# A change to a kernel

A Trainium2 kernel in Tile for eight cores. Each change is traced through the code before it is run; then its result is given, and at the end why.

## The inputs

From the reference program:

~~~python
kernel_name = 'mk_adj_resnorm_d2_adj_r2_d65467'
_drawn_inputs = setup_float32
def setup_float32(seed: int=0):
    np.random.seed(seed)
    _w = jnp.asarray
    def _rec_inputs():
        import jax
        import jax.numpy as jnp
        _gk = jax.random.key(0)
        x = -0.000929 + 1 * jax.random.normal(jax.random.fold_in(_gk, 1), (8192, 64), jnp.float32)
        _a = jax.random.bernoulli(jax.random.fold_in(_gk, 2), 0.000976562, (8192, 8192))
        _a = jnp.logical_or(_a, jnp.swapaxes(_a, -1, -2))
        _a = jnp.logical_or(_a, jnp.eye(8192, dtype=bool))
        _af = _a.astype(jnp.float32)
        _af = _af * jax.random.uniform(jax.random.fold_in(_gk, 3), (8192, 8192), jnp.float32, 0.05, 1)
        adj = _af
        return (x, adj)
    x, adj = _rec_inputs()
    def _L0_gnn_setup():
        import jax, jax.numpy as jnp
        import numpy as np
        N = 8192
        IN_C = 64
        OUT_C = 64
        key = jax.random.key(0)
        k1, k2, k3 = jax.random.split(key, 3)
        x = jax.random.normal(k1, (N, IN_C), dtype=jnp.float32)
        adj = jax.random.uniform(k2, (N, N), dtype=jnp.float32)
        scale = jnp.sqrt(6.0 / (IN_C + OUT_C))
        weight = jax.random.uniform(k3, (IN_C, OUT_C), dtype=jnp.float32, minval=-scale, maxval=scale)
        return {'x': x, 'adj': adj, 'weight': weight}
    _L0_gnn_all = _L0_gnn_setup()
    _L0_gnn_in = {k: v for k, v in _L0_gnn_all.items() if k in ('weight',)}
    del _L0_gnn_all
    def _L1_gnn_setup():
        import jax, jax.numpy as jnp
        import numpy as np
        N = 8192
        IN_C = 64
        OUT_C = 64
        key = jax.random.key(0)
        k1, k2, k3 = jax.random.split(key, 3)
        g_data = jax.random.normal(k1, (N, IN_C), dtype=jnp.float32)
        g_adj = jax.random.uniform(k2, (N, N), dtype=jnp.float32)
        bound = 1.44 * np.sqrt(6.0 / (IN_C + OUT_C))
        W = jax.random.uniform(k3, (IN_C, OUT_C), dtype=jnp.float32, minval=-bound, maxval=bound)
        return {'g_data': g_data, 'g_adj': g_adj, 'W': W}
    _L1_gnn_all = _L1_gnn_setup()
    _L1_gnn_in = {k: v for k, v in _L1_gnn_all.items() if k in ('W',)}
    del _L1_gnn_all
    return {'x': x, 'adj': adj, 'L0_gnn_weight': _L0_gnn_in['weight'], 'L1_gnn_W': _L1_gnn_in['W']}
def setup_float32(seed=0):
    import zlib
    import numpy as np
    out = dict(_drawn_inputs(seed))
    spreads = {}
    factors = {}
    for name, (base, spread) in spreads.items():
        noise = np.random.default_rng([zlib.crc32(name.encode()), seed]).standard_normal(out[name].shape)
        drawn = base * np.exp(spread * noise) if base else spread * noise
        out[name] = jnp.asarray(drawn.astype(out[name].dtype))
    for name, factor in factors.items():
        out[name] = (out[name] * factor).astype(out[name].dtype)
    return out
def setup_inputs():
    return {k: jnp.asarray(v).astype(jnp.bfloat16) for k, v in setup_float32(0).items()}
~~~

## The kernel

This version passes the check below.

~~~python
import concourse.bass as bass
import concourse.tile as tile
from concourse import mybir
BF = mybir.dt.bfloat16
F32 = mybir.dt.float32
ALU = mybir.AluOpType
ACT = mybir.ActivationFunctionType
ENG = mybir.EngineType
N, C, P, NCORE, G = 8192, 64, 128, 8, 8
ROWS = N // NCORE
EPS = 1e-5
def input_shard_spec():
    return {"adj": (("core_a", "core_b", "hbm"), None)}
def kernel(tc, ins, outs):
    nc = tc.nc
    x, adj, w0, w1 = ins["x"], ins["adj"], ins["L0_gnn_weight"], ins["L1_gnn_W"]
    out = outs[0]
    groups = [list(range(NCORE))]
    with (
        tc.sbuf_pool(name="big", bufs=1) as big,
        tc.sbuf_pool(name="stage", bufs=6) as stage,
        tc.sbuf_pool(name="small", bufs=2) as small,
        tc.psum_pool(name="pacc", bufs=1) as pacc,
        tc.psum_pool(name="pz", bufs=2) as pz,
        tc.psum_pool(name="pw", bufs=2) as pw,
        tc.collective(
            replica_groups=groups,
            shared_outs=[
                (U := big.tile([P, NCORE, G, C], BF, name="U"))[:],
                (OUT := big.tile([P, NCORE, G, C], BF, name="OUT"))[:],
            ],
            sems=G + 2,
        ) as cc,
    ):
        T = [big.tile([P, 4, 32, P, 2], BF, name=f"T{h}") for h in range(2)]
        V = big.tile([P, NCORE, G, C + 1], BF, name="V")
        xraw = small.tile([P, G, C], BF, name="xraw")
        xown = big.tile([P, G, C + 1], BF, name="xown")
        uown = big.tile([P, G, C], BF, name="uown")
        oown = big.tile([P, G, C], BF, name="oown")
        ub = big.tile([P, G, C], BF, name="ub")
        x1p = big.tile([P, G, C], F32, name="x1p")
        x1 = big.tile([P, G, C], F32, name="x1")
        dinv = big.tile([P, G], F32, name="dinv")
        ident = big.tile([P, P], BF, name="ident")
        w0d = big.tile([P, P], BF, name="w0d")
        w1d = big.tile([C, C], BF, name="w1d")
        epst = big.tile([P, 1], F32, name="epst")
        acc = [pacc.tile([P, 8, C], F32, name=f"acc{q}") for q in range(4)]
        xst = T[1][:, 3, 0:16].rearrange("p k r s -> p (k r s)").rearrange("p (R e) -> p R e", R=NCORE)
        for i in range(2):
            nc.sync.dma_start(
                out=xst[:, 4 * i : 4 * i + 4],
                in_=x[i * (N // 2) : (i + 1) * (N // 2), :].rearrange("(R p g) c -> p R (g c)", R=4, g=G),
            )
        nc.vector.memset(w0d[:], 0.0)
        nc.vector.memset(epst[:], EPS)
        nc.gpsimd.dma_start(out=w0d[0:C, 0:C], in_=w0[:, :])
        nc.gpsimd.dma_start(out=w0d[C:P, C:P], in_=w0[:, :])
        nc.gpsimd.dma_start(out=w1d[:], in_=w1[:, :])
        pid = nc.gpsimd.partition_id()
        nc.gpsimd.dma_start(
            out=xraw[:], in_=x[bass.ds(pid * ROWS, ROWS), :].rearrange("(p g) c -> p g c", g=G)
        )
        nc.gpsimd.memset(ident[:], 0.0)
        nc.gpsimd.affine_select(
            out=ident[:], in_=ident[:], compare_op=ALU.not_equal, fill=1.0, base=0,
            pattern=[[-1, P]], channel_multiplier=1,
        )
        nc.gpsimd.memset(V[:, :, :, C : C + 1], 1.0)
        nc.gpsimd.memset(xown[:, :, C : C + 1], 1.0)
        nc.gpsimd.tensor_copy(out=xown[:, :, 0:C], in_=xraw[:])
        av = adj[:, :].rearrange("(t r g) (B a f) -> g t a r B f", t=4, g=G, B=NCORE, a=4)
        def load_rows(g, t):
            st = stage.tile([P, NCORE, 256], BF, name="st")
            for a in range(4):
                nc.sync.dma_start(out=st[32 * a : 32 * a + 32], in_=av[g, t, a])
            nc.vector.transpose(
                T[g // 4][:, g % 4, :, 32 * t : 32 * t + 32, :].rearrange("p k r s -> p k (r s)").bitcast(F32),
                st[:].rearrange("p B f -> p (B f)").bitcast(F32).rearrange("p (B q b) -> p B b q", q=32, b=4),
            )
        ct = {}
        def cols_dma(g, B, side):
            if B // 2 not in ct:
                ct[B // 2] = stage.tile([P, 2, 4, 256], BF, name="st")
            for a in range(4):
                soft = a == 3 or (a == 2 and B % 2 == 1)
                if soft == side:
                    (nc.gpsimd if soft else nc.sync).dma_start(
                        out=ct[B // 2][32 * a : 32 * a + 32, B % 2],
                        in_=av[g, :, a, :, B].rearrange("t r f -> r t f"),
                    )
        def cols_turn(g, B):
            nc.vector.transpose(
                T[g // 4][:, g % 4, 4 * B : 4 * B + 4].rearrange("p k i s -> p k (i s)").bitcast(F32)
                .rearrange("p k (t r) -> p t k r", t=4),
                ct[B // 2][:, B % 2].rearrange("p t f -> p (t f)").bitcast(F32)
                .rearrange("p (t q b) -> p t b q", q=32, b=4),
            )
        xTt = {}
        def vb_in(q):
            pt = pw.tile([P, 4, P], BF, name="pw")
            xv = xst[:, q].rearrange("p (k e) -> p k e", e=P)
            for k in range(4):
                nc.tensor.transpose(pt[:, k, :], xv[:, k, :], ident[:])
            xTt[q] = small.tile([P, 4, P], BF, name="xT")
            nc.scalar.copy(out=xTt[q][:], in_=pt[:])
        def vb_out(q):
            pv = acc[q % 4]
            for k in range(4):
                nc.tensor.matmul(pv[:, 2 * k : 2 * k + 2, :], xTt[q][:, k, :], w0d[:], start=True, stop=True)
            nc.scalar.copy(out=V[:, q, :, 0:C], in_=pv[:])
        zt = {}
        def l0(g, b0=0, b1=NCORE):
            if b0 == 0:
                zt[g] = pz.tile([P, 512], F32, name="z")
                nc.tensor.matmul(zt[g][:, 0 : C + 1], ident[:], xown[:, g, :], start=True, stop=False)
            for R in range(b0, b1):
                for gk in range(G):
                    nc.tensor.matmul(
                        zt[g][:, 0 : C + 1], T[g // 4][:, g % 4, R * 4 + gk // 2, :, gk % 2], V[:, R, gk, :],
                        start=False, stop=(R == NCORE - 1 and gk == G - 1),
                    )
        lnt = {}
        def ln_a(g):
            z = zt[g]
            st6 = small.tile([P, 6], F32, name="st6")
            mv = small.tile([P, 2], F32, name="mv")
            rs = small.tile([P, 2], F32, name="rs")
            m1 = small.tile([P, 1], F32, name="m1")
            lnt[g] = (mv, rs, m1)
            nc.vector.bn_stats(out=st6[:], in_=z[:, 0:C])
            nc.vector.tensor_scalar(out=rs[:, 1:2], in0=z[:, C : C + 1], scalar1=1e-30, scalar2=None, op0=ALU.max)
            nc.vector.bn_aggr(out=mv[:], in_=st6[:])
            nc.scalar.activation(out=rs[:, 1:2], in_=rs[:, 1:2], func=ACT.Sqrt)
            nc.scalar.activation(out=rs[:, 0:1], in_=mv[:, 1:2], func=ACT.Sqrt, bias=epst[:])
            nc.vector.tensor_scalar(out=m1[:], in0=z[:, C : C + 1], scalar1=0.0, scalar2=None, op0=ALU.is_gt)
        def ln_b(g):
            mv, rs, m1 = lnt[g]
            z = zt[g]
            nb = small.tile([P, 2], F32, name="nb")
            nc.vector.reciprocal(out=rs[:], in_=rs[:])
            if g == G - 1:
                nc.vector.tensor_scalar(
                    out=nb[:, 1:2], in0=rs[:, 0:1], scalar1=rs[:, 1:2], scalar2=m1[:], op0=ALU.mult, op1=ALU.mult
                )
                nc.vector.tensor_scalar(
                    out=ub[:, g, :], in0=z[:, 0:C], scalar1=mv[:, 0:1], scalar2=nb[:, 1:2],
                    op0=ALU.subtract, op1=ALU.mult,
                )
            nc.vector.tensor_tensor(out=dinv[:, g : g + 1], in0=rs[:, 1:2], in1=m1[:], op=ALU.mult)
            nc.vector.tensor_scalar(
                out=nb[:, 0:1], in0=mv[:, 0:1], scalar1=rs[:, 0:1], scalar2=-1.0, op0=ALU.mult, op1=ALU.mult
            )
            if g < G - 1:
                nc.scalar.activation(out=x1[:, g, :], in_=z[:, 0:C], func=ACT.Identity, bias=nb[:, 0:1], scale=rs[:, 0:1])
                nc.scalar.activation(out=ub[:, g, :], in_=x1[:, g, :], func=ACT.Identity, scale=dinv[:, g : g + 1])
        def resid(g):
            if g == G - 1:
                mv, rs, _ = lnt[g]
                nc.vector.tensor_scalar(
                    out=x1[:, g, :], in0=zt[g][:, 0:C], scalar1=mv[:, 0:1], scalar2=rs[:, 0:1],
                    op0=ALU.subtract, op1=ALU.mult,
                )
            nc.gpsimd.tensor_scalar(
                out=x1p[:, g, :], in0=uown[:, g, :], scalar1=dinv[:, g : g + 1], scalar2=None, op0=ALU.mult
            )
            nc.gpsimd.tensor_tensor(out=x1p[:, g, :], in0=x1p[:, g, :], in1=x1[:, g, :], op=ALU.add)
        def broadcast(dst, src, sem):
            inc = cc.remote_dma_broadcast_einops(
                dst.rearrange("p R g c -> p R (g c)"), src.rearrange("p g c -> p (g c)"),
                remote_sem=sem, repeat="R p f -> S p R f",
            )
            cc.wait_inc(sem, inc, acquire=[dst])
        uTt = {}
        def exchange_in(g):
            pt = pw.tile([P, P], BF, name="pw")
            uTt[g] = small.tile([P, P], BF, name="uT")
            nc.tensor.transpose(pt[0:C, :], ub[:, g, :], ident[:])
            nc.scalar.copy(out=uTt[g][0:C, :], in_=pt[0:C, :])
        def exchange_out(g):
            pv = pw.tile([P, P], F32, name="pw")
            nc.tensor.matmul(pv[:, 0:C], uTt[g][0:C, :], w1d[0:C, :], start=True, stop=True)
            nc.scalar.copy(out=uown[:, g, :], in_=pv[:, 0:C])
            broadcast(U[:, :, g : g + 1, :], uown[:, g : g + 1, :], cc.sems[g])
            resid(g)
        started = set()
        def l1(rows, cols, Rs=range(NCORE)):
            for gr in rows:
                q = gr // 2
                for R in Rs:
                    for g in cols:
                        nc.tensor.matmul(
                            acc[q][:, gr % 2, :],
                            T[gr // 4][:, gr % 4, R * 4 + g // 2, :, g % 2],
                            U[:, R, g, :],
                            start=q not in started, stop=False, skip_group_check=True,
                        )
                        started.add(q)
        fin = []
        for h in range(2):
            fin.append({
                "y": big.tile([P, 4, C], F32, name=f"yf{h}"),
                "st6": big.tile([P, 4, 6], F32, name=f"st6f{h}"),
                "mv": big.tile([P, 4, 2], F32, name=f"mvf{h}"),
                "rs": big.tile([P, 4, 1], F32, name=f"rsf{h}"),
                "nm": big.tile([P, 4, 1], F32, name=f"nmf{h}"),
            })
        def fin_y(h, dve):
            y = fin[h]["y"]
            for gl in (0, 1) if dve else (2, 3):
                g = 4 * h + gl
                o = acc[g // 2][:, g % 2, :]
                if dve:
                    nc.vector.scalar_tensor_tensor(
                        out=y[:, gl, :], in0=o, scalar=dinv[:, g : g + 1], in1=x1p[:, g, :], op0=ALU.mult, op1=ALU.add
                    )
                else:
                    nc.scalar.activation(out=y[:, gl, :], in_=o, func=ACT.Identity, scale=dinv[:, g : g + 1])
                    nc.gpsimd.tensor_tensor(out=y[:, gl, :], in0=y[:, gl, :], in1=x1p[:, g, :], op=ALU.add)
        def fin_stats(h, gls):
            for gl in gls:
                nc.vector.bn_stats(out=fin[h]["st6"][:, gl, :], in_=fin[h]["y"][:, gl, :])
        def fin_var(h):
            for gl in range(4):
                nc.vector.bn_aggr(out=fin[h]["mv"][:, gl, :], in_=fin[h]["st6"][:, gl, :])
            nc.scalar.activation(out=fin[h]["rs"][:], in_=fin[h]["mv"][:, :, 1:2], func=ACT.Sqrt, bias=epst[:])
        def fin_norm(h, who):
            y, mv, rs, nm = (fin[h][k] for k in ("y", "mv", "rs", "nm"))
            nc.vector.reciprocal(out=rs[:], in_=rs[:])
            nc.vector.scalar_tensor_tensor(
                out=nm[:], in0=mv[:, :, 0:1], scalar=-1.0, in1=rs[:], op0=ALU.mult, op1=ALU.mult
            )
            for gl in range(4):
                g = 4 * h + gl
                if who[gl] == "A":
                    nc.scalar.activation(
                        out=oown[:, g, :], in_=y[:, gl, :], func=ACT.Identity, bias=nm[:, gl, :], scale=rs[:, gl, :]
                    )
                else:
                    (nc.vector if who[gl] == "V" else nc.gpsimd).tensor_scalar(
                        out=oown[:, g, :], in0=y[:, gl, :], scalar1=mv[:, gl, 0:1], scalar2=rs[:, gl, :],
                        op0=ALU.subtract, op1=ALU.mult,
                    )
        def send_out(h):
            gs = slice(4 * h, 4 * h + 4)
            broadcast(OUT[:, :, gs, :], oown[:, gs, :], cc.sems[G + h])
            nc.sync.dma_start(
                out=out[:, :].rearrange("(R p g) c -> p R g c", R=NCORE, g=G)[:, :, gs, :].rearrange("p R g c -> p R (g c)"),
                in_=OUT[:, :, gs, :].rearrange("p R g c -> p R (g c)"),
            )
        with tc.manual_schedule(engines={ENG.PE, ENG.DVE, ENG.SP, ENG.Pool, ENG.Activation}):
            for g in range(G - 1):
                for t in range(4):
                    load_rows(g, t)
                    if g == 0:
                        vb_in(2 * t)
                        if t:
                            vb_out(2 * t - 1)
                        vb_in(2 * t + 1)
                        vb_out(2 * t)
                        if t == 3:
                            vb_out(7)
                    if g and t == (2 if g < 3 else 1):
                        ln_a(g - 1)
                    if g >= 3 and t == 2:
                        ln_b(g - 1)
                    if g == 6 and t == 1:
                        cols_dma(7, 0, True)
                        cols_dma(7, 1, True)
                    if g == 6 and t == 3:
                        for B in range(2, NCORE):
                            cols_dma(7, B, True)
                if g and g < 3:
                    ln_b(g - 1)
                l0(g, 0, 4)
                if g:
                    exchange_in(g - 1)
                l0(g, 4, 6)
                if g:
                    exchange_out(g - 1)
                l0(g, 6, 8)
                if 2 <= g < 6:
                    if g == 2:
                        l1([0, 1], [0])
                    l1([g], range(g - 1))
                    l1(range(g + 1), [g - 1])
            for B in range(NCORE):
                cols_dma(7, B, False)
            for B in range(4):
                cols_turn(7, B)
            l0(7, 0, 3)
            ln_a(6)
            l1([6], range(5))
            l0(7, 3, 4)
            cols_turn(7, 4)
            ln_b(6)
            l0(7, 4, 5)
            exchange_in(6)
            l1([0, 1], [5])
            exchange_out(6)
            for B in range(5, 8):
                cols_turn(7, B)
                l0(7, B, B + 1)
                if B < 7:
                    l1([B - 3], [5])
            ln_a(7)
            ln_b(7)
            l1([4, 5, 6], [5])
            l1([7], range(4))
            exchange_in(7)
            l1([7], [4, 5])
            exchange_out(7)
            l1(range(8), [6])
            l1(range(8), [7])
            fin_y(0, True)
            fin_stats(0, (0, 1))
            fin_y(0, False)
            fin_y(1, True)
            fin_stats(0, (2, 3))
            fin_y(1, False)
            fin_var(0)
            fin_stats(1, (0, 1))
            fin_norm(0, "VAAP")
            fin_stats(1, (2, 3))
            fin_var(1)
            send_out(0)
            fin_norm(1, "VVAA")
            send_out(1)
~~~

## The check

Each version is built for the chip and then run in the instruction-level simulator with its race detector on. The run must end, and the outputs must be finite and agree with the reference within bounds. A version can fail by a data race, a semaphore race, a deadlock, NaN or inf, wrong values, a read of memory that it has not written, or a refusal by the build. The simulator fills memory that was never written with NaN and refuses most reads of bytes that still belong to an earlier tile. Tile gives a tile its slot at its first write; tiles of one tag take their slots in the order in which the code first writes them, while other ready work may be reordered; a deadlock over slots is found when the kernel is built.

## Change 1, to the kernel above

~~~diff
--- before.py
+++ after.py
@@ -1,6 +1,8 @@
 import concourse.bass as bass
 import concourse.tile as tile
 from concourse import mybir
+from concourse.libnrt import CoreAddress
+from concourse.replica_groups import get_dma_mask_from_physical, logical_to_physical_core_id
 BF = mybir.dt.bfloat16
 F32 = mybir.dt.float32
 ALU = mybir.AluOpType
@@ -208,7 +210,7 @@
             })
         def fin_y(h, dve):
             y = fin[h]["y"]
-            for gl in (0, 1) if dve else (2, 3):
+            for gl in (2, 3) if dve else (0, 1):
                 g = 4 * h + gl
                 o = acc[g // 2][:, g % 2, :]
                 if dve:
@@ -242,13 +244,32 @@
                         out=oown[:, g, :], in0=y[:, gl, :], scalar1=mv[:, gl, 0:1], scalar2=rs[:, gl, :],
                         op0=ALU.subtract, op1=ALU.mult,
                     )
-        def send_out(h):
-            gs = slice(4 * h, 4 * h + 4)
-            broadcast(OUT[:, :, gs, :], oown[:, gs, :], cc.sems[G + h])
-            nc.sync.dma_start(
-                out=out[:, :].rearrange("(R p g) c -> p R g c", R=NCORE, g=G)[:, :, gs, :].rearrange("p R g c -> p R (g c)"),
-                in_=OUT[:, :, gs, :].rearrange("p R g c -> p R (g c)"),
-            )
+        half = [slice(0, 4), slice(4, 8)]
+        def gather_out():
+            for arm in tc.SwitchCoreId([ENG.Pool], n=512):
+                rank = arm.logical % NCORE
+                chip = [
+                    logical_to_physical_core_id(arm.logical - rank + r, arm.node_id_4) for r in range(NCORE)
+                ]
+                if rank:
+                    to = CoreAddress.from_physical(chip[0])
+                    for h in range(2):
+                        cc.remote_dma(
+                            OUT[:, rank, half[h], :].rearrange("p g c -> p (g c)"),
+                            oown[:, half[h], :].rearrange("p g c -> p (g c)"),
+                            remote_sem=cc.sems[G + h], pid=to.pnc, routing_id=to.rid,
+                            dma_engine_mask=get_dma_mask_from_physical(arm.pa.phys, chip[0]),
+                        )
+                else:
+                    inc = sum(get_dma_mask_from_physical(c, chip[0]).bit_count() for c in chip[1:])
+                    for h in range(2):
+                        cc.wait_inc(cc.sems[G + h], inc, acquire=[OUT[:, 1:, half[h], :]])
+        def store_out(h):
+            ov = out[:, :].rearrange("(R p g) c -> p R g c", R=NCORE, g=G)
+            for eng, src, R0, R1 in ((nc.scalar, oown[:, half[h], :], 0, 1), (nc.sync, OUT[:, 1:, half[h], :], 1, NCORE)):
+                dst = ov[:, R0:R1, half[h], :].rearrange("p R g c -> p R (g c)")
+                src = src.rearrange("p g c -> p (g c)") if R1 == 1 else src.rearrange("p R g c -> p R (g c)")
+                eng.dma_start(out=dst[:, 0, :] if R1 == 1 else dst, in_=src)
         with tc.manual_schedule(engines={ENG.PE, ENG.DVE, ENG.SP, ENG.Pool, ENG.Activation}):
             for g in range(G - 1):
                 for t in range(4):
@@ -313,17 +334,17 @@
             exchange_out(7)
             l1(range(8), [6])
             l1(range(8), [7])
+            fin_y(0, False)
             fin_y(0, True)
-            fin_stats(0, (0, 1))
-            fin_y(0, False)
-            fin_y(1, True)
             fin_stats(0, (2, 3))
             fin_y(1, False)
+            fin_stats(0, (0, 1))
             fin_var(0)
-            fin_stats(1, (0, 1))
+            fin_y(1, True)
             fin_norm(0, "VAAP")
-            fin_stats(1, (2, 3))
+            fin_stats(1, range(4))
             fin_var(1)
-            send_out(0)
             fin_norm(1, "VVAA")
-            send_out(1)
+        gather_out()
+        store_out(0)
+        store_out(1)
~~~

### Trace

1. The hunks, in diff order.
- Imports: `CoreAddress`, `get_dma_mask_from_physical` and `logical_to_physical_core_id` are added.
- `fin_y`: DVE now takes gl 2,3 and ScalarE plus Pool take gl 0,1. It touches `acc[0..3]`, `y`, `x1p` and `dinv`.
- `send_out` is removed: two broadcasts into `OUT` on `cc.sems[8]` and `cc.sems[9]`, their two waits, and two SP stores.
- `gather_out` is added: a Pool switch over core id. Nonzero ranks send `oown` to `OUT[:, rank, ...]` of chip[0], and rank 0 waits.
- `store_out` is added: `oown` goes to the R=0 rows of `out` on the ACT queue, and `OUT[:, 1:]` goes to R=1..7 on SP.
- Tail order: the `fin_*` calls are permuted, and the gather and stores sit outside `manual_schedule`.

2. `fin_y` banks. Each `acc` tile is [128, 8, 64] F32, which is 2048 bytes and so one bank. For h=0, `g // 2` gives acc[0] for gl 0,1 (ScalarE) and acc[1] for gl 2,3 (DVE). For h=1 they are acc[2] and acc[3]. Can ScalarE and DVE share a bank here? Each bank has one reader, so no ACT/DVE pair meets. The last matmuls, `l1(range(8), [7])`, write all four banks before either reader, and Tile tracks that dependency. PSUM pools: pacc 4, pz 2, pw 2, total 8 banks, unchanged.

3. Are the operands of `fin_y` legal after the swap? The Pool op is `nc.gpsimd.tensor_tensor(out=y[:, gl, :], in0=y[:, gl, :], in1=x1p[:, g, :]`, all SBUF. The DVE `scalar_tensor_tensor` has one PSUM tensor (`o`) and one SBUF tensor (`x1p`), so it stays within one PSUM tensor input. `x1p` for g = 0..7 is written by `resid(g)` in `exchange_out(g)`, with g=7 last before the tail.

4. Could the new queue order form a cycle?
- DVE: y(0; 2,3), stats(0; 2,3), stats(0; 0,1), four aggr, y(1; 2,3), reciprocal and nm for h=0, normalise g=0, stats(1; 0..3), aggr, norm 1.
- ACT: y(0; 0,1), y(1; 0,1), sqrt(0), normalise g=1,2, sqrt(1), normalise g=6,7.
- Pool: add g=0,1, add g=4,5, normalise g=3.
- stats(0; 0,1) waits for Pool adds 0,1, which wait for ACT's first two activations. Those need only acc and dinv.
- sqrt(0) waits for the DVE aggr, which precedes y(1; 2,3).
- reciprocal(0) waits for sqrt(0). ACT reaches it after y(1; 0,1), which needs only PSUM and dinv.
- stats(1; 0,1) waits for Pool adds 4,5. sqrt(1) follows ACT normalise 1,2, which need nm(0), earlier on DVE.

Every edge points backwards in this listing, so there is no cycle.

5. Are all statistics written before they are aggregated? h=0: (2,3) then (0,1), then `fin_var(0)`. h=1: `range(4)`, then `fin_var(1)`. All four slots of `st6` exist each time. `oown`: "VAAP" fills g 0..3 and "VVAA" fills g 4..7, both before `gather_out()`.

6. Gather counts. A sender with rank r issues two remote DMAs, h=0 on `cc.sems[8]` and h=1 on `cc.sems[9]`, with mask `get_dma_mask_from_physical(arm.pa.phys, chip[0])`. Rank 0 waits for `sum(... .bit_count() for c in chip[1:])`, seven terms.
- rank 1 writes `OUT[:, 1, ...]` and contributes its mask's bit count.
- rank 4 writes index 4.
- rank 7 writes index 7.

The sum covers exactly the seven sources with the same function and destination. Assuming one increment per mask bit, the full count is reached only when all seven blocks have landed. Do the halves share a semaphore? No, `G + h` separates them, and `sems=G + 2` gives indices 0..9. The removed broadcasts took their waits with them, so nothing waits for the old count. The internals of `SwitchCoreId` and the remote call are not printed, so no fault is assigned to them.

7. Could a fast sender write `OUT` on rank 0 while it is in use? `OUT` is read only by `store_out`, after the wait with `acquire=[OUT[:, 1:, half[h], :]]`. It shares no slot: the pool is `big`, bufs=1, with its own name. Seven destinations are disjoint in R.

8. Store shapes. ACT: dst `ov[:, 0:1, 0:4, :]` becomes [128, 1, 256], then `dst[:, 0, :]` is [128, 256]; src `oown[:, 0:4, :]` is [128, 256]. SP: dst is [128, 7, 256] and src `OUT[:, 1:, 0:4, :]` is [128, 7, 256]. These agree, and both queues carry plain bf16 copies. The two DMAs write disjoint R blocks of `out`, so no order between them is needed.

9. Who writes `OUT[:, 1:]` before the SP store, core by core? On rank 0, seven remote writes cover R=1..7, and `oown` supplies R=0. On rank 3, the taken arm is `if rank:`, which writes only to `to = CoreAddress.from_physical(chip[0])`. Nothing writes rank 3's own `OUT`: no memset, no local copy, no broadcast, and all senders target chip[0]. Yet `store_out(0)` and `store_out(1)` stand outside the switch and run everywhere. Rank 3 therefore reads `OUT[:, 1:, half[h], :]`, 7 × 256 elements per partition per half, never written. Ranks 1 to 7 do the same.

10. What reaches `out` on those ranks? Never-written memory is filled with NaN, so rows R=1..7 get NaN. Rows R=0 get rank 3's own `oown`, which belongs at R=3. The removed `broadcast` had filled all eight R blocks on every core. Could only rank 0's `out` be compared? That choice is not printed, and it would hide the bad rows while leaving the unwritten reads in place on seven cores.

11. Space: `OUT` keeps its size and no tile is added.

12. Weighing. The finish reorder, the banks, the semaphore sums and the shapes hold. The one fault is on ranks 1..7: the SP store reads `OUT[:, 1:]` with no writer on any schedule. The unwritten read comes first, with NaN output rows as its consequence. The forecast is a failure on a read of never-written memory, with real room for a pass if only rank 0's result counts and a copy of unwritten bytes is tolerated.

Verdict before the run: it reads memory that it has not written, or goes out of bounds (chance of passing: 42 in 100).

### Result

The version read memory that it had not written, or went out of bounds.

~~~text
concourse.bass_interp.WorkerFailure: Worker process crashed during simulation: 2 (exit code 1), 3 (exit code 1), 4 (exit code 1), 5 (exit code 1), 6 (exit code 1), 7 (exit code 1), 8 (exit code 1)
Worker 2 raised RuntimeError: Attempt to read data for sbuf tensor OUT_113 (id: 7) accessed memory that's uninitialized
(The other workers' errors are in this exception's `raised`, and on stderr.)
~~~

## Trying a fix

Step 9 found this fault. Worker 2's unwritten `OUT_113` is `OUT`, which only the core behind `chip[0]` receives; `store_out` reads `OUT[:, 1:]` everywhere, and workers 2 to 8 crash. The gather makes rank 0 the holder, so both stores belong in its Pool arm, after `cc.wait_inc`.

~~~diff
--- before.py
+++ after.py
@@ -265,7 +265,8 @@
                     for h in range(2):
                         cc.wait_inc(cc.sems[G + h], inc, acquire=[OUT[:, 1:, half[h], :]])
+                        store_out(h)
         def store_out(h):
             ov = out[:, :].rearrange("(R p g) c -> p R g c", R=NCORE, g=G)
-            for eng, src, R0, R1 in ((nc.scalar, oown[:, half[h], :], 0, 1), (nc.sync, OUT[:, 1:, half[h], :], 1, NCORE)):
+            for eng, src, R0, R1 in ((nc.gpsimd, oown[:, half[h], :], 0, 1), (nc.gpsimd, OUT[:, 1:, half[h], :], 1, NCORE)):
                 dst = ov[:, R0:R1, half[h], :].rearrange("p R g c -> p R (g c)")
                 src = src.rearrange("p g c -> p (g c)") if R1 == 1 else src.rearrange("p R g c -> p R (g c)")
@@ -347,4 +348,2 @@
             fin_norm(1, "VVAA")
         gather_out()
-        store_out(0)
-        store_out(1)
~~~

Only rank 0 now reads `OUT`, after the count of its seven senders, and its stores stay on Pool, the one engine the switch names. Ranks 1 to 7 send and store nothing, so their `out` stays unwritten. If the check compares every core's `out`, that fails as NaN; which cores are compared is not printed. The remote counts, hidden until now by the crash, are a smaller risk. Chance of passing: 60 in 100.

The patched version passed the check.

The run confirms that, in the simulator, with both stores in rank 0's arm no core reads unwritten `OUT`; the patched version was not run on a chip. The patch cures the fault and keeps the gather. It gives up the separate ACT and SP queues: all four stores go through Pool. The pass suggests that the check does not compare the `out` of ranks 1 to 7, now unwritten, but does not prove it. Naming SP and Activation in the switch is an untested alternative.

## Why change 1 failed

The rule comes from the check: a store's read of SBUF that the version has not written is a failure, whatever later becomes of the bytes. Before the change, `broadcast(OUT[:, :, gs, :], ...)` filled all eight R blocks on every core, and its `cc.wait_inc(sem, inc, acquire=[dst])` held the SP store until they had landed. On a chip the failing version's sending cores would copy leftover bytes; whether that matters depends on whether their `out` is used.

The trace in hindsight. The forecast of a failure was right, and step 9 decided it. Step 6 rested on a guess, "Assuming one increment per mask bit", and left the switch and the remote call unseen; the patched version keeps those lines and passes, which supports the seven-term sum in the simulator. Step 10's doubt, whether only rank 0's `out` is compared, likely resolves to yes, since the patched version leaves the other cores' `out` unwritten and passes. Steps 10 and 12 foresaw NaN rows in `out` on ranks 1 to 7; the run refused the read itself, so the stores put no such rows there. Step 12's room for a tolerated copy of unwritten bytes is closed by the message.

To carry over. When an all-core broadcast becomes a gather to one core, check that every core that runs a read of the destination still has its own copy of those bytes written; the cores that only send have not.
